# A change to a kernel

A Trainium2 kernel in raw Bass for eight cores. Each change is traced through the code before it is run; then its result is given, and at the end why.

## The inputs

From the reference program:

~~~python
kernel_name = 'mk_adaln_ffn_d2_seqx_r4_e9cbd0'
~~~

The reference program's inputs, by name, type and shape, before any split over the cores:

~~~text
x: float32 [64, 64, 1024]
cond_128: float32 [64, 128]
fside_S_0: float32 [64]
L0_cond_W0: float32 [128, 128]
L0_cond_b0: float32 [128]
L0_cond_W1: float32 [128, 128]
L0_cond_b1: float32 [128]
L0_cond_W2: float32 [128, 8]
L0_cond_b2: float32 [8]
L0_cond_weight: float32 [8, 64, 64, 1]
L0_cond_bias_k: float32 [8, 64]
L0_ffn_A: float32 [64, 16, 1024]
L0_ffn_B: float32 [64, 1024, 16]
L0_ffn_Wr: float32 [64, 1024]
L1_cond_weight: float32 [64, 16, 9]
L1_cond_c_weight: float32 [64, 128]
L1_ffn_qw: int32 [1024, 1024]
L1_ffn_sw: float32 []
L1_ffn_bias: float32 [1024]
~~~

## The kernel

This version passes the check below. Parts that the changes do not touch are left out, as marked.

~~~python
import numpy as np
import concourse.bass as bass
from concourse import mybir
from contextlib import ExitStack
NCORES = 8
def adaln_ffn_core(nc, x, xa, mlp, rowvec, mixk, wr, a1, an, b, q, conv_taps, sw, bias, out):
    f32, f32r, bf16, i32 = mybir.dt.float32, mybir.dt.float32r, mybir.dt.bfloat16, mybir.dt.int32
    ALU, ACT, AX = mybir.AluOpType, mybir.ActivationFunctionType, mybir.AxisListType
    P = 128
    T, _, L = x.shape
    NG, CG = 4, 16
    C = NG * CG
    BT = P // C
    NB = BT * T
    NK = rowvec.shape[1] // T - C // T
    ROWS = T * P
    E = HID = P
    LC = L // P
    KX = wr.shape[1] // LC
    JC = an.shape[0]
    R = JC * P // KX
    D = NO = L
    HALF = 512
    KH = JC // 2
    SCALING = 32.0 / R
    LOWEST = -3.4028234663852886e38
    PH = P // CG
    M = L // PH
    PAD = 4
    NQ = 2
    OG = C // NG
    assert M == P and PH * OG == P and BT == 2 and NB * C == ROWS == HALF and D == 2 * HALF and JC * P == 2 * HALF
    EMB, W0, B0, W1, B1, W2 = 0, NB, NB + HID, NB + HID + 1, NB + 2 * HID + 1, NB + 2 * HID + 2
    B2, FSIDE = 0, T * NK
    WK = 0
    CW = WK + C * NK
    OWN = CW + C
    DIAG = OWN + BT
    BIAS_K = DIAG + NK
    MIXK = BIAS_K + P
    with ExitStack() as ctx:
        base = -(-nc.sbuf_base // 64) * 64
        SIZE = {f32: 4, f32r: 4, i32: 4, bf16: 2}
        free = [base]
        def sb(name, shape, dt=f32, at=free):
            size = SIZE[dt]
            for n in shape[1:]:
                size *= n
            here = at[0]
            at[0] += -(-size // 32) * 32
            return nc.alloc_sbuf_tensor_at(name, shape, dt, offset=here)
# ... lines 52 to 54 left out
        NRAW = 4
# ... lines 56 to 81 left out
        NLATE = 3
# ... lines 83 to 122 left out
        agg_w = sb("agg_w", [P, T, P], f32, xb_at)
        prod = sb("prod", [P, 2, C, NK], f32, xb_at)
        assert xb_at[0] <= xb_end
        bias_hi = sb("bias_hi", [P, T, P], f32r, stage_at)
        ones_r = sb("ones_r", [P, P], f32r, stage_at)
        assert stage_at[0] <= stage_end
        mlp_sb = sb("mlp_sb", [P, NB + 2 * HID + 2 + NK], f32, early_at)
        mixk_sb = sb("mixk_sb", [P, MIXK], f32, early_at)
        rowvec_sb = sb("rowvec_sb", [1, T * NK + C], f32, early_at)
        h_mlp = sb("h_mlp", [HID, 2, NB], f32, early_at)
        h_own = sb("h_own", [HID, T, P], f32, early_at)
        ones = sb("ones", [P, P], f32, early_at)
        l_max = sb("l_max", [P, T], f32, early_at)
        l_sum = sb("l_sum", [P, T], f32, early_at)
        l_inv = sb("l_inv", [P, T], f32, early_at)
        l_exp = sb("l_exp", [P, T, NK], f32, early_at)
        att = sb("att", [P, T, NK], f32, early_at)
        att_diag = sb("att_diag", [P, T, NK], f32, early_at)
        att_own = sb("att_own", [P, T], f32, early_at)
        agg_sum = sb("agg_sum", [P, 2, C], f32, early_at)
        rsw = sb("rsw", [P, KX], f32, early_at)
        warm = sb("warm", [P, 1], f32, early_at)
        assert early_at[0] <= b_hi_end
        s_pre = sb("s_pre", [P, T, KX], f32, early2_at)
        s_all = sb("s_all", [P, T, KX], f32, early2_at)
        best = sb("best", [P, T, 2, 8], f32, early2_at)
        e_sum = sb("e_sum", [P, T], f32, early2_at)
        e_inv = sb("e_inv", [P, T], f32, early2_at)
        gates = sb("gates", [P, T, P // KX, KX], f32, early2_at)
        stack2 = sb("stack2", [P, KX], f32, early2_at)
        ctx_own = sb("ctx_own", [NB, C], f32, early2_at)
        filler = sb("filler", [P, HALF], bf16, early2_at)
        assert early2_at[0] <= b_lo_end
        s_cut = prod[:, 0, :, :].rearrange("p c k -> p (c k)")[:, 0:T * KX].rearrange("p (t k) -> p t k", k=KX)
        s_rest = prod[:, 1, :, :].rearrange("p c k -> p (c k)")[:, 0:T * KX].rearrange("p (t k) -> p t k", k=KX)
        s_exp = prod[:, 0, :, :].rearrange("p c k -> p (c k)")[:, T * KX:2 * T * KX].rearrange("p (t k) -> p t k", k=KX)
        ctx_rows = nc.dram_tensor("ctx_rows", [NB, C], f32, kind="Internal").ap()
        x1_phases = nc.dram_tensor("x1_phases", [T, PH, P, M], f32, kind="Internal").ap()
        ps = ctx.enter_context(nc.psum_tensor("ps", [P, 8, HALF], f32))
        P0 = (0, 1, 2, 3)
        SC_T, SMALL, AGG_B = 4, 5, 7
        MLP, LOGITS, CTX = 0, 2 * NB, 2 * NB + T * NK
        P1 = (6, 7, 0, 1)
        S_PRE, SC, G_T = 0, T * KX, 6
        MIX = ((2, 3, 4, 5), (6, 7, 0, 1), (6, 7, 0, 1), (6, 7, 0, 1))
        X1 = (2, 3)
        Z = (4, 6)
        Y = (0, 1)
        def sem(name):
            return ctx.enter_context(nc.semaphore(name))
        mlp_in, rowvec_in, mixk_in = sem("mlp_in"), sem("rowvec_in"), sem("mixk_in")
        x_in = [sem(f"x_in{t}") for t in range(T)]
        wr_in, taps_in, bias_in = sem("wr_in"), sem("taps_in"), sem("bias_in")
        raw_in = [sem(f"raw_in{i}") for i in range(len(slots))]
        zeroed, consts, stack_sb, filler_sb = sem("zeroed"), sem("consts"), sem("stack_sb"), sem("filler_sb")
        hid_ps, hid_sb, h_own_sb, logits_ps = sem("hid_ps"), sem("hid_sb"), sem("h_own_sb"), sem("logits_ps")
        soft, soft_exp, att_sb, att_own_sb = sem("soft"), sem("soft_exp"), sem("att_sb"), sem("att_own_sb")
        x_hi_sb, x_lo_sb, x_bf_sb = sem("x_hi_sb"), sem("x_lo_sb"), sem("x_bf_sb")
        a0_hi_sb, a1_hi_sb, a0_lo_sb, a1_lo_sb = sem("a0_hi_sb"), sem("a1_hi_sb"), sem("a0_lo_sb"), sem("a1_lo_sb")
        step_ps, p_ps, p_hi_sb, p_lo_sb = sem("step_ps"), sem("p_ps"), sem("p_hi_sb"), sem("p_lo_sb")
        mix_step, agg_w_sb, agg_hi_sb, agg_lo_sb = sem("mix_step"), sem("agg_w_sb"), sem("agg_hi_sb"), sem("agg_lo_sb")
        agg_bf_sb = sem("agg_bf_sb")
        ones_r_sb, bias_hi_sb, bias_lo_sb = sem("ones_r_sb"), sem("bias_hi_sb"), sem("bias_lo_sb")
        bias_terms_sb, agg_b_ps, agg_b_sb = sem("bias_terms_sb"), sem("agg_b_ps"), sem("agg_b_sb")
        ctx_ps, ctx_sb, ctx_out, ctx_in = sem("ctx_ps"), sem("ctx_sb"), sem("ctx_out"), sem("ctx_in")
        wr_hi_sb, wr_lo_sb, rsw_sb, rs_sb = sem("wr_hi_sb"), sem("wr_lo_sb"), sem("rsw_sb"), sem("rs_sb")
        sc_t_ps, sc_t_sb, s_pre_ps, s_pre_sb, sc_ps = (sem("sc_t_ps"), sem("sc_t_sb"), sem("s_pre_ps"), sem("s_pre_sb"),
# ... lines 190 to 193 left out
        taps_hi_sb, taps_lo_sb, taps_bf_sb = sem("taps_hi_sb"), sem("taps_lo_sb"), sem("taps_bf_sb")
        h_ps, h_lead, h_sum, hg_sb = sem("h_ps"), sem("h_lead"), sem("h_sum"), sem("hg_sb")
        hg_hi_sb, hg_lo_sb, hg_bf_sb = sem("hg_hi_sb"), sem("hg_lo_sb"), sem("hg_bf_sb")
        x1_ps, x1_ph_sb, x1_sb, x1_bias = sem("x1_ps"), sem("x1_ph_sb"), sem("x1_sb"), sem("x1_bias")
# ... lines 198 to 203 left out
        LOADS = [(("xa", 0), 4), (("xa", 1), 5), (("xa", 2), 6), (("xa", 3), 7), (("xa", 4), 8), (("xa", 5), 9),
                 (("xa", 6), 10), (("xa", 7), 0), (("a1", 0), 1), (("a1", 1), 2), (("a1", 2), 3), (("a1", 3), 4),
                 (("an", 0), 5), (("an", 1), 6), (("an", 2), 7), (("an", 3), 8),
                 (("an", 4), 0), (("an", 5), 1), (("an", 6), 2), (("an", 7), 3)]
# ... lines 208 to 210 left out
        ORDER = [load for load, _ in LOADS]
        SLOT = dict(LOADS)
        SOURCE = {"xa": xa, "a1": a1, "an": an, "b": b, "q": q}
        def users(which, n):
            place = ORDER.index((which, n))
            return [load for load in ORDER[:place] if SLOT[load] == SLOT[which, n]]
        def raw_of(which, n):
            return slots[SLOT[which, n]]
        def raw_arrived(which, n):
            return raw_in[SLOT[which, n]], 16 * (len(users(which, n)) + 1)
        def a_lo_of(c):
            return a_lo[:, c, :]
        def a1_raw(c):
            return raw_of("a1", c // 2)[:, c % 2 * HALF:(c % 2 + 1) * HALF]
        def pair(t, half):
            at = MIX[t][2 * half]
            return ps[:, at:at + 2, :].rearrange("p k n -> p (k n)").rearrange("p (c u n) -> p c u n", u=2, n=P)
        block = ctx.enter_context(nc.Block())
        @block.sync
        def _(sp):
            def raw_free(which, n):
                if which == "xa":
                    sp.wait_ge(x_lo_sb, n + 1)
                    sp.wait_ge(a0_lo_sb, n + 1)
                elif which == "a1":
                    sp.wait_ge(a1_lo_sb, 2 * n + 2)
                elif which == "an":
                    sp.wait_ge(rs_sb, n + 1)
                elif which == "b":
                    sp.wait_ge(b_lo_sb, n + 1)
                else:
                    sp.wait_ge(q_sb, n + 1)
            def load(which, n):
                if users(which, n):
                    raw_free(*users(which, n)[-1])
                slot = SLOT[which, n]
                dst = slots[slot][:, :]
                sp.dma_start(dst.bitcast(i32) if which == "q" else dst, SOURCE[which][n, :, :]).then_inc(raw_in[slot], 16)
            sp.dma_start(mlp_sb[:, :], mlp).then_inc(mlp_in, 16)
            load("xa", 0)
            sp.dma_start(rowvec_sb[:, :], rowvec).then_inc(rowvec_in, 16)
            load("xa", 1)
            load("xa", 2)
            sp.dma_start(mixk_sb[:, :], mixk).then_inc(mixk_in, 16)
            load("xa", 3)
            load("xa", 4)
            sp.dma_start(wr_raw[:, :, :].rearrange("p c k -> p (c k)"), wr).then_inc(wr_in, 16)
            for c in range(5, LC):
                load("xa", c)
            for n in range(LC // 2):
                load("a1", n)
            for n in range(4):
                load("an", n)
            for n in range(3):
                load("b", n)
            sp.wait_ge(ctx_sb, 1)
            sp.dma_start(ctx_rows, ctx_own[:, :]).then_inc(ctx_out, 16)
            for n in range(4, JC):
                load("an", n)
            sp.wait_ge(ctx_out, 16)
            for n in range(3, 7):
                load("b", n)
            sp.wait_ge(sc_t_ps, 1)
            sp.dma_start(xb[:, 0, :], x[0, :, :]).then_inc(x_in[0], 16)
# ... lines 275 to 279 left out
            sp.dma_start(xb[:, 2, :], x[2, :, :]).then_inc(x_in[2], 16)
            load("b", 7)
            sp.wait_ge(gates_sb, 1 + P // KX)
            sp.dma_start(xb[:, 3, :], x[3, :, :]).then_inc(x_in[3], 16)
            sp.dma_start(taps_raw[:, :, :, :].rearrange("p q g n -> p (q g n)"), conv_taps).then_inc(taps_in, 16)
            sp.dma_start(sw_bc[:, :], sw.broadcast_to([P, 1])).then_inc(bias_in, 16)
            sp.dma_start(bias_bc[:, :], bias.broadcast_to([P, NO])).then_inc(bias_in, 16)
            sp.dma_start(ctx_bc[:, :], ctx_rows.rearrange("(one b) o -> one (b o)", one=1)
                         .broadcast_to([P, NB * C])).then_inc(ctx_in, 16)
            for n in range(LC):
                load("q", n)
            def to_runs(t):
                sp.wait_ge(x1_ph_sb, 2 * (t + 1))
                sp.dma_start(x1_phases[t].rearrange("h r m -> r h m"), x1_ph[:, :, :]).then_inc(x1_phases_in[t], 16)
                if t == 0:
                    sp.wait_ge(runs_zeroed, 2)
                else:
                    sp.wait_ge(runs_lo_sb, BT * t)
                sp.wait_ge(x1_phases_in[t], 16)
                for lo, m0 in ((0, 1), (PAD, 0)):
                    sp.dma_start(runs[lo * CG:(lo + PAD) * CG, :, m0:m0 + M],
                                 x1_phases[t, PAD - lo:2 * PAD - lo, :, :].rearrange("h (c a) m -> (h c) a m", c=CG)).then_inc(runs_in[t], 16)
            def store(t):
                for h in range(2):
                    sp.wait_ge(y_sb, 2 * t + h + 1)
                    hs = slice(h * HALF, (h + 1) * HALF)
                    sp.dma_start(out[t, :, hs], xb[:, t, hs]).then_inc(y_out, 16)
# ... lines 307 to 312 left out
        def _(pool):
            pool.memset(ident[:, :], 0.0).then_inc(zeroed, 1)
            pool.wait_ge(zeroed, 1)
            pool.affine_select(out=ident[:, :], in_=ident[:, :], compare_op=ALU.not_equal, fill=1.0,
                               base=0, pattern=[[-1, P]], channel_multiplier=1).then_inc(consts, 1)
            pool.memset(ones[:, :], 1.0).then_inc(consts, 1)
            def hg_round(t, half):
                cs, ts = slice(half * KH, (half + 1) * KH), slice(t * P, (t + 1) * P)
                pool.wait_ge(hg_hi_sb, 2 * t + half + 1)
                pool.tensor_copy(hg_bf[:, cs, ts], hg_hi[:, cs, ts].bitcast(f32)).then_inc(hg_bf_sb, 1)
            def add_bias(t):
                pool.wait_ge(x1_sb, 2 * (t + 1))
                pool.tensor_tensor(xb[:, t, :], xb[:, t, :], bias_bc[:, :], ALU.add).then_inc(x1_bias, 1)
            pool.wait_ge(mixk_in, 16)
            pool.wait_ge(att_own_sb, 2)
            pool.tensor_tensor(bias_terms[:, :, :], mixk_sb[:, BIAS_K:BIAS_K + P].unsqueeze(1).broadcast_to([P, T, P]),
                               att_own[:, :].unsqueeze(2).broadcast_to([P, T, P]), ALU.mult).then_inc(bias_terms_sb, 1)
            pool.wait_ge(bias_in, 32)
            for t in range(T):
                for half in range(2):
                    hg_round(t, half)
                if t >= 1:
                    add_bias(t - 1)
            add_bias(T - 1)
        @block.scalar
        def _(act):
            act.wait_ge(consts, 1)
            act.activation(warm[:, :], ident[:, 0:1], ACT.Gelu)
            act.wait_ge(mlp_in, 16)
            for n, at in enumerate((B0, B1)):
                act.wait_ge(hid_ps, n + 1)
                act.activation(h_mlp[:, n, :], ps[:, SMALL, MLP + n * NB:MLP + (n + 1) * NB], ACT.Gelu,
                               bias=mlp_sb[:, at:at + 1]).then_inc(hid_sb, 1)
            def xa_lead(c):
                act.wait_ge(*raw_arrived("xa", c))
                act.activation(x_hi[:, c, :], raw_of("xa", c)[:, 0:ROWS], ACT.Copy).then_inc(x_hi_sb, 1)
                act.activation(a_hi[:, c, :], raw_of("xa", c)[:, ROWS:ROWS + HALF], ACT.Copy).then_inc(a0_hi_sb, 1)
                act.wait_ge(x_hi_sb, c + 1)
                act.activation(x_bf[:, c, :], x_hi[:, c, :].bitcast(f32), ACT.Copy).then_inc(x_bf_sb, 1)
            def a_lead(c):
                if c < LC - 1:
                    act.wait_ge(step_ps, c + 1)
                else:
                    act.wait_ge(p_ps, T)
                act.wait_ge(*raw_arrived("a1", c // 2))
                act.activation(a_hi[:, c, :], a1_raw(c), ACT.Copy).then_inc(a1_hi_sb, 1)
            def row_sum(n):
                act.wait_ge(*raw_arrived("an", n))
                act.activation(raw_of("an", n)[:, :], raw_of("an", n)[:, :], ACT.Copy,
                               accum_out=rs_t[:, n:n + 1]).then_inc(rs_sb, 1)
            def p_lead(half, t):
                act.wait_ge(p_ps, T * half + t + 1)
                act.activation(p_hi[:, t, half * HALF:(half + 1) * HALF], ps[:, (P0, P1)[half][t], :],
                               ACT.Copy).then_inc(p_hi_sb, 1)
            def agg_lead(t):
                act.wait_ge(agg_w_sb, t + 1)
                act.activation(agg_hl[:, t, 0, :], agg_w[:, t, :], ACT.Copy).then_inc(agg_hi_sb, 1)
                act.wait_ge(agg_hi_sb, t + 1)
                act.activation(agg_bf[:, t, :], agg_hl[:, t, 0, :].bitcast(f32), ACT.Copy).then_inc(agg_bf_sb, 1)
            def b_lead(n):
                act.wait_ge(*raw_arrived("b", n))
                if n == 0:
                    act.wait_ge(a1_lo_sb, LC)
                elif n <= 4:
                    act.wait_ge(rs_sb, n)
                if n >= JC - NLATE:
                    act.wait_ge(sc_ps, 1)
                act.activation(b_hi[:, n, :], raw_of("b", n)[:, :], ACT.Copy).then_inc(b_hi_sb, 1)
            def q_float(n):
                act.wait_ge(*raw_arrived("q", n))
                act.activation(q_hi[:, n, :], raw_of("q", n)[:, :].bitcast(i32), ACT.Copy).then_inc(q_sb, 1)
            def hg_lead(t, half):
                act.wait_ge(hg_sb, 2 * t + half + 1)
                act.activation(hg_hi[:, half * KH:(half + 1) * KH, t * P:(t + 1) * P], stage[:, half, :, :],
                               ACT.Copy).then_inc(hg_hi_sb, 1)
            def runs_lead(t):
                act.wait_ge(runs_in[t], 32)
                if t >= 1:
                    act.wait_ge(conv_ps, BT * t)
                for bt in range(BT):
                    gs = slice(bt * NG, (bt + 1) * NG)
                    act.activation(runs_hi[:, gs, :], runs[:, gs, :], ACT.Copy).then_inc(runs_hi_sb, 1)
            def z_lead(t):
                act.wait_ge(z_sb, BT * (t + 1))
                if t >= 2:
                    act.wait_ge(y_ps, 2 * (t - 1))
                for h in range(2):
                    hs = slice(h * PH // 2, (h + 1) * PH // 2)
                    act.activation(z_hi[t % 2][:, hs, :], z[:, hs, :], ACT.Copy).then_inc(z_hi_sb, 1)
            act.activation(warm[:, :], ident[:, 0:1], ACT.Exp)
            xa_lead(0)
            xa_lead(1)
            xa_lead(2)
            xa_lead(3)
            act.wait_ge(soft, 2)
            act.activation(l_exp[:, :, :], l_exp[:, :, :], ACT.Exp).then_inc(soft_exp, 1)
            xa_lead(4)
            act.wait_ge(wr_in, 16)
            act.activation(wr_parts[:, :, 0:KX], wr_raw[:, :, :], ACT.Copy).then_inc(wr_hi_sb, 1)
            xa_lead(5)
            xa_lead(6)
            act.wait_ge(ctx_ps, 1)
            act.activation(ctx_own[:, :], ps[0:NB, SMALL, CTX:CTX + C], ACT.Copy).then_inc(ctx_sb, 1)
            xa_lead(7)
            act.wait_ge(consts, 2)
            act.activation(ones_r[:, :], ones[:, :], ACT.Copy).then_inc(ones_r_sb, 1)
            act.wait_ge(bias_terms_sb, 1)
            act.activation(bias_hi[:, :, :], bias_terms[:, :, :], ACT.Copy).then_inc(bias_hi_sb, 1)
            a_lead(0)
            a_lead(1)
            a_lead(2)
            agg_lead(0)
            a_lead(3)
            a_lead(4)
            agg_lead(1)
            act.wait_ge(agg_b_ps, 1)
            act.activation(agg_b[:, :, :].rearrange("p t n -> p (t n)"), ps[:, AGG_B, :], ACT.Copy).then_inc(agg_b_sb, 1)
            a_lead(5)
            row_sum(0)
# ... lines 432 to 436 left out
            act.wait_ge(sc_t_ps, 1)
            act.activation(sc_t[:, :], ps[:, SC_T, :], ACT.Copy).then_inc(sc_t_sb, 1)
            row_sum(3)
            a_lead(7)
            for t in range(T):
                p_lead(0, t)
            b_lead(0)
            row_sum(4)
            row_sum(5)
            p_lead(1, 0)
            row_sum(6)
            act.wait_ge(gate_step, 2)
            act.activation(s_exp, s_exp, ACT.Exp).then_inc(gate_exp, 1)
            row_sum(7)
            b_lead(1)
            b_lead(2)
            p_lead(1, 1)
            b_lead(3)
            b_lead(4)
            b_lead(5)
            p_lead(1, 2)
            act.wait_ge(g_t_ps, 1)
            act.activation(g_t[:, :], ps[:, G_T, :], ACT.Copy).then_inc(g_t_sb, 1)
            b_lead(6)
            hg_lead(0, 0)
            hg_lead(0, 1)
            p_lead(1, 3)
            b_lead(7)
            hg_lead(1, 0)
            hg_lead(1, 1)
            act.wait_ge(b_lo_sb, JC)
            act.wait_ge(taps_in, 16)
            act.activation(taps[:, :, :, 0, :], taps_raw[:, :, :, :], ACT.Copy).then_inc(taps_hi_sb, 1)
            act.wait_ge(taps_hi_sb, 1)
            act.activation(taps_bf[:, :, :, :], taps[:, :, :, 0, :].bitcast(f32), ACT.Copy).then_inc(taps_bf_sb, 1)
            act.wait_ge(p_ps, 2 * T)
            act.wait_ge(h_ps, 8)
            for n in range(LC):
                q_float(n)
            hg_lead(2, 0)
            hg_lead(2, 1)
            hg_lead(3, 0)
            hg_lead(3, 1)
# ... lines 480 to 484 left out
        def _(dve):
            dve.memset(filler[:, :], 1.0).then_inc(filler_sb, 1)
            dve.wait_ge(consts, 1)
            dve.tensor_tensor(stack2[:, :], ident[:, 0:KX], ident[:, KX:2 * KX], ALU.add).then_inc(stack_sb, 1)
            def xa_rest(c):
                dve.wait_ge(x_hi_sb, c + 1)
                dve.tensor_tensor(x_lo[:, c, :], raw_of("xa", c)[:, 0:ROWS], x_hi[:, c, :].bitcast(f32),
                                  ALU.subtract).then_inc(x_lo_sb, 1)
                dve.wait_ge(a0_hi_sb, c + 1)
                dve.tensor_tensor(a_lo_of(c), raw_of("xa", c)[:, ROWS:ROWS + HALF], a_hi[:, c, :].bitcast(f32),
                                  ALU.subtract).then_inc(a0_lo_sb, 1)
            def a_rest(c):
                dve.wait_ge(a1_hi_sb, c + 1)
                dve.tensor_tensor(a_lo_of(c), a1_raw(c), a_hi[:, c, :].bitcast(f32), ALU.subtract).then_inc(a1_lo_sb, 1)
            def mix_terms(t):
                kernels = mixk_sb[:, WK:WK + C * NK].rearrange("p (o k) -> p o k", k=NK)
                dve.tensor_tensor(prod[:, t % 2, :, :], kernels, att[:, t, :].unsqueeze(1).broadcast_to([P, C, NK]),
                                  ALU.mult).then_inc(mix_step, 1)
            def mix_sum(t):
                dve.wait_ge(mix_step, 2 * t + 1)
                dve.tensor_reduce(agg_sum[:, t % 2, :], prod[:, t % 2, :, :], AX.X, ALU.add).then_inc(mix_step, 1)
                dve.wait_ge(mix_step, 2 * t + 2)
                dve.tensor_tensor(agg_w[:, t, :].rearrange("p (c b g) -> p c b g", b=BT, g=NG),
                                  agg_sum[:, t % 2, :].rearrange("p (c g) -> p c g", g=NG).unsqueeze(2).broadcast_to([P, CG, BT, NG]),
                                  mixk_sb[:, OWN:OWN + BT].unsqueeze(1).unsqueeze(3).broadcast_to([P, CG, BT, NG]),
                                  ALU.mult).then_inc(agg_w_sb, 1)
            def agg_rest(t):
                dve.wait_ge(agg_hi_sb, t + 1)
                dve.tensor_tensor(agg_hl[:, t, 1, :], agg_w[:, t, :], agg_hl[:, t, 0, :].bitcast(f32),
                                  ALU.subtract).then_inc(agg_lo_sb, 1)
            def p_rest(half, t):
                ks = slice(half * HALF, (half + 1) * HALF)
                dve.wait_ge(p_hi_sb, T * half + t + 1)
                dve.tensor_tensor(p_lo[:, t, ks], ps[:, (P0, P1)[half][t], :], p_hi[:, t, ks].bitcast(f32),
                                  ALU.subtract).then_inc(p_lo_sb, 1)
            def gated_sum(t):
                for half in range(2):
                    if t >= 1:
                        dve.wait_ge(hg_lo_sb, 2 * (t - 1) + half + 1)
                    dve.wait_ge(h_ps, 4 * t + 2 * half + 2)
                    for c in range(KH):
                        n = half * KH + c
                        last = dve.scalar_tensor_tensor(out=stage[:, half, c, :], in0=agg_b[:, t, :], scalar=rs_t[:, n:n + 1],
                                                        in1=pair(t, half)[:, c, 0, :], op0=ALU.mult, op1=ALU.add)
                    last.then_inc(h_lead, 1)
                for half in range(2):
                    dve.wait_ge(h_lead, 2 * t + half + 1)
                    dve.tensor_tensor(stage[:, half, :, :], pair(t, half)[:, :, 1, :], stage[:, half, :, :],
                                      ALU.add).then_inc(h_sum, 1)
            def gated(t):
                ts = slice(t * P, (t + 1) * P)
                for half in range(2):
                    dve.wait_ge(h_sum, 2 * t + half + 1)
                    dve.tensor_tensor(stage[:, half, :, :], stage[:, half, :, :],
                                      g_t[:, ts].unsqueeze(1).broadcast_to([P, KH, P]), ALU.mult).then_inc(hg_sb, 1)
            def hg_rest(t):
                for half in range(2):
                    cs, ts = slice(half * KH, (half + 1) * KH), slice(t * P, (t + 1) * P)
                    dve.wait_ge(hg_hi_sb, 2 * t + half + 1)
                    dve.tensor_tensor(hg_lo[:, cs, ts], stage[:, half, :, :], hg_hi[:, cs, ts].bitcast(f32),
                                      ALU.subtract).then_inc(hg_lo_sb, 1)
            def b_rest(n):
                dve.wait_ge(b_hi_sb, n + 1)
                if n == JC - NLATE:
                    dve.wait_ge(g_t_ps, 1)
                dve.tensor_tensor(b_lo[:, n, :], raw_of("b", n)[:, :], b_hi[:, n, :].bitcast(f32),
                                  ALU.subtract).then_inc(b_lo_sb, 1)
            def x1_half(t, h):
                xs = xb[:, t, h * HALF:(h + 1) * HALF]
                dve.wait_ge(x1_ps, 2 * t + h + 1)
                dve.wait_ge(x_in[t], 16)
                if t >= 1 and h == 0:
                    dve.wait_ge(x1_phases_in[t - 1], 16)
                dve.scalar_tensor_tensor(out=x1_ph[:, :, h * HALF // PH:(h + 1) * HALF // PH].rearrange("p h m -> p m h"),
                                         in0=ps[:, X1[h], :].rearrange("p (m h) -> p m h", h=PH), scalar=SCALING,
                                         in1=xs.rearrange("p (m h) -> p m h", h=PH),
                                         op0=ALU.mult, op1=ALU.add).then_inc(x1_ph_sb, 1)
                dve.scalar_tensor_tensor(out=xs, in0=ps[:, X1[h], :], scalar=SCALING, in1=xs,
                                         op0=ALU.mult, op1=ALU.add).then_inc(x1_sb, 1)
            def runs_rest(t):
                for bt in range(BT):
                    gs = slice(bt * NG, (bt + 1) * NG)
                    dve.wait_ge(runs_hi_sb, BT * t + bt + 1)
                    dve.tensor_tensor(runs_lo[:, gs, :], runs[:, gs, :], runs_hi[:, gs, :].bitcast(f32),
                                      ALU.subtract).then_inc(runs_lo_sb, 1)
# ... lines 570 to 581 left out
                    dve.wait_ge(z_step, n + 1)
                    dve.tensor_tensor(zs, parts[:, 1, :, :, :], zs, ALU.add).then_inc(z_sb, 1)
            def z_rest(t):
                for h in range(2):
                    hs = slice(h * PH // 2, (h + 1) * PH // 2)
                    dve.wait_ge(z_hi_sb, 2 * t + h + 1)
                    dve.tensor_tensor(z_lo[t % 2][:, hs, :], z[:, hs, :], z_hi[t % 2][:, hs, :].bitcast(f32),
                                      ALU.subtract).then_inc(z_lo_sb, 1)
            def result(t):
                dve.wait_ge(x1_bias, t + 1)
                for h in range(2):
                    xs = xb[:, t, h * HALF:(h + 1) * HALF]
                    dve.wait_ge(y_ps, 2 * t + h + 1)
                    dve.scalar_tensor_tensor(out=xs, in0=ps[:, Y[h], :], scalar=sw_bc[:, 0:1], in1=xs,
                                             op0=ALU.mult, op1=ALU.add).then_inc(y_sb, 1)
            dve.wait_ge(hid_sb, 2)
            for t in range(T):
                dve.tensor_copy(h_own[:, t, :].rearrange("p (c b g) -> p c b g", b=BT, g=NG),
                                h_mlp[:, 1, t * BT:(t + 1) * BT].unsqueeze(1).unsqueeze(3).broadcast_to([HID, CG, BT, NG])
                                ).then_inc(h_own_sb, 1)
            xa_rest(0)
            xa_rest(1)
            xa_rest(2)
            logits = ps[:, SMALL, LOGITS:LOGITS + T * NK].rearrange("p (t k) -> p t k", k=NK)
            dve.wait_ge(logits_ps, 1)
            dve.tensor_reduce(l_max[:, :], logits, AX.X, ALU.max).then_inc(soft, 1)
            dve.wait_ge(soft, 1)
            dve.tensor_tensor(l_exp[:, :, :], logits, l_max[:, :].unsqueeze(2).broadcast_to([P, T, NK]),
                              ALU.subtract).then_inc(soft, 1)
            xa_rest(3)
            xa_rest(4)
            dve.wait_ge(soft_exp, 1)
            dve.tensor_reduce(l_sum[:, :], l_exp[:, :, :], AX.X, ALU.add).then_inc(soft, 1)
            dve.wait_ge(soft, 3)
            dve.reciprocal(l_inv[:, :], l_sum[:, :]).then_inc(soft, 1)
            dve.wait_ge(soft, 4)
            dve.tensor_tensor(att[:, :, :], l_exp[:, :, :], l_inv[:, :].unsqueeze(2).broadcast_to([P, T, NK]),
                              ALU.mult).then_inc(att_sb, 1)
            dve.wait_ge(mixk_in, 16)
            dve.wait_ge(att_sb, 1)
            dve.tensor_tensor(att_diag[:, :, :], att[:, :, :],
                              mixk_sb[:, DIAG:DIAG + NK].unsqueeze(1).broadcast_to([P, T, NK]), ALU.mult).then_inc(att_own_sb, 1)
            xa_rest(5)
            dve.wait_ge(att_own_sb, 1)
            dve.tensor_reduce(att_own[:, :], att_diag[:, :, :], AX.X, ALU.add).then_inc(att_own_sb, 1)
            dve.wait_ge(wr_hi_sb, 1)
            dve.tensor_tensor(wr_parts[:, :, KX:2 * KX], wr_raw[:, :, :], wr_parts[:, :, 0:KX].bitcast(f32),
                              ALU.subtract).then_inc(wr_lo_sb, 1)
            xa_rest(6)
            mix_terms(0)
            xa_rest(7)
            mix_sum(0)
            mix_terms(1)
# ... lines 635 to 655 left out
            dve.wait_ge(s_pre_ps, 1)
            dve.tensor_copy(s_pre[:, :, :], ps[:, SMALL, S_PRE:S_PRE + T * KX].rearrange("p (t k) -> p t k", k=KX)).then_inc(s_pre_sb, 1)
            a_rest(7)
            p_rest(0, 2)
            p_rest(0, 3)
            b_rest(0)
            dve.wait_ge(sc_ps, 1)
            dve.tensor_copy(s_all[:, :, :], ps[:, SMALL, SC:SC + T * KX].rearrange("p (t k) -> p t k", k=KX)).then_inc(gate_step, 1)
            dve.wait_ge(gate_step, 1)
            for t in range(T):
                last = dve.max(best[:, t, 0, :], s_all[:, t, :])
            last.then_inc(gates_sb, 1)
            dve.wait_ge(gates_sb, 1)
            dve.tensor_tensor(s_exp, s_all[:, :, :], best[:, :, 0, 0:1].broadcast_to([P, T, KX]), ALU.subtract).then_inc(gate_step, 1)
            for t in range(T):
                last = dve.match_replace(s_cut[:, t, :], best[:, t, 0, :], s_all[:, t, :], LOWEST)
# ... lines 672 to 689 left out
            dve.wait_ge(gate_step, 8)
            for u in range(P // KX):
                dve.tensor_tensor(gates[:, :, u, :], s_exp, e_inv[:, :].unsqueeze(2).broadcast_to([P, T, KX]),
                                  ALU.mult).then_inc(gates_sb, 1)
            b_rest(1)
            p_rest(1, 1)
            dve.wait_ge(agg_b_sb, 1)
            dve.wait_ge(rs_sb, JC)
            gated_sum(0)
            b_rest(2)
            b_rest(3)
            p_rest(1, 2)
            dve.wait_ge(g_t_sb, 1)
            gated(0)
            hg_rest(0)
            b_rest(4)
            p_rest(1, 3)
            b_rest(5)
            b_rest(6)
            b_rest(7)
            gated_sum(1)
            gated(1)
            hg_rest(1)
            dve.wait_ge(taps_hi_sb, 1)
            dve.tensor_tensor(taps[:, :, :, 1, :], taps_raw[:, :, :, :], taps[:, :, :, 0, :].bitcast(f32),
                              ALU.subtract).then_inc(taps_lo_sb, 1)
            dve.wait_ge(taps_lo_sb, 1)
            dve.memset(runs[0:PAD * CG, :, 0:1], 0.0).then_inc(runs_zeroed, 1)
            dve.memset(runs[PAD * CG:P, :, M:M + 1], 0.0).then_inc(runs_zeroed, 1)
            dve.wait_ge(bias_in, 32)
            dve.wait_ge(ctx_in, 16)
            x1_half(0, 0)
            x1_half(0, 1)
# ... lines 723 to 751 left out
        def _(pe):
            def keep_clock(n):
                for _ in range(n):
                    pe.matmul(ps[:, P1[0], :], filler[:, 0:P], filler[:, :], start=True, stop=True)
            def hidden_part(bank, c, t, part, first, final):
                w, v = (x_hi, x_lo, x_bf)[part], a_lo_of(c) if part == 2 else a_hi[:, c, :]
                return pe.matmul(ps[:, bank, :], w[:, c, t * P:(t + 1) * P], v,
                                 start=(first and part == 0), stop=(final and part == 2))
            def step(c):
                for part in range(3):
                    if part == 0:
                        pe.wait_ge(a0_hi_sb, c + 1)
                    elif part == 1:
                        pe.wait_ge(x_lo_sb, c + 1)
                    else:
                        pe.wait_ge(x_bf_sb, c + 1)
                        pe.wait_ge(a0_lo_sb, c + 1)
                    for t in range(T):
                        last = hidden_part(P0[t], c, t, part, c == 0, c == LC - 1)
                        if c == LC - 1 and part == 2:
                            last.then_inc(p_ps, 1)
                if c < LC - 1:
                    last.then_inc(step_ps, 1)
            def rest_of(t, chunks):
                for c in chunks:
                    if t == 0:
                        pe.wait_ge(a1_lo_sb, c + 1)
                    for part in range(2):
                        hidden_part(P1[t], c, t, part, c == 0, False)
                for c in chunks:
                    last = hidden_part(P1[t], c, t, 2, False, c == LC - 1)
                if chunks[-1] == LC - 1:
                    last.then_inc(p_ps, 1)
            def scores_t(c):
                for part, v in enumerate((x_hi, x_lo)):
                    last = pe.matmul(ps[:, SC_T, :], wr_parts[:, c, :], v[:, c, :],
                                     start=(c == 0 and part == 0), stop=(c == LC - 1 and part == 1))
                if c == LC - 1:
                    last.then_inc(sc_t_ps, 1)
            def mixed(t):
                for n in range(JC):
                    at = n % 2 * 2 * P
                    bank = MIX[t][n // 2]
                    ks = slice(n * P, (n + 1) * P)
                    pe.matmul(ps[:, bank, at:at + 2 * P], p_hi[:, t, ks], agg_hl[:, t, :, :].rearrange("p u n -> p (u n)"),
                              start=True, stop=False)
                    last = pe.matmul(ps[:, bank, at:at + P], p_lo[:, t, ks], agg_bf[:, t, :], start=False, stop=True)
                    if n % 2 == 1:
                        last.then_inc(h_ps, 1)
            def project(t):
                ts = slice(t * P, (t + 1) * P)
                def lead(h, c):
                    hs = slice(h * HALF, (h + 1) * HALF)
                    pe.matmul(ps[:, X1[h], :], hg_hi[:, c, ts], b_hi[:, c, hs], start=(c == 0), stop=False)
                    pe.matmul(ps[:, X1[h], :], hg_lo[:, c, ts], b_hi[:, c, hs], start=False, stop=False)
                def rest(h, c):
                    hs = slice(h * HALF, (h + 1) * HALF)
                    return pe.matmul(ps[:, X1[h], :], hg_bf[:, c, ts], b_lo[:, c, hs], start=False, stop=(c == JC - 1))
                for h in range(2):
                    if t >= 1:
                        pe.wait_ge(x1_sb, 2 * (t - 1) + h + 1)
                    for c in range(JC):
                        if h == 0 and c % KH == 0:
                            pe.wait_ge(hg_lo_sb, 2 * t + c // KH + 1)
                        if h == 0 and t == 0:
                            pe.wait_ge(b_hi_sb, c + 1)
                        lead(h, c)
                    if t >= 1:
                        if h == 0:
                            pe.wait_ge(hg_bf_sb, 2 * t + 2)
                        for c in range(JC):
                            last = rest(h, c)
                        last.then_inc(x1_ps, 1)
                if t == 0:
                    pe.wait_ge(hg_bf_sb, 2)
                    for h in range(2):
                        for c in range(JC):
                            if h == 0:
                                pe.wait_ge(b_lo_sb, c + 1)
                            last = rest(h, c)
                        last.then_inc(x1_ps, 1)
            def convolve(t):
                for bt in range(BT):
# ... lines 835 to 837 left out
                    def lead(g, s):
                        at = g % 2 * 2 * P
                        return pe.matmul(ps[:, Z[bt] + g // 2, at:at + 2 * P], runs_hi[:, bt * NG + g, s:s + M],
                                         taps[:, s, g, :, :].rearrange("p u n -> p (u n)"), start=(s == 0), stop=(s == NQ - 1))
                    def rest(g, s):
                        at = g % 2 * 2 * P
                        pe.matmul(ps[:, Z[bt] + g // 2, at:at + P], runs_lo[:, bt * NG + g, s:s + M], taps_bf[:, s, g, :],
                                  start=False, stop=False)
                    for pair_of in ((0, 2), (1, 3)):
                        for g in pair_of:
# ... lines 848 to 852 left out
                            last = lead(g, 1)
                    last.then_inc(conv_ps, 1)
            def quantized(t):
                for h in range(2):
                    hs = slice(h * HALF, (h + 1) * HALF)
                    if t >= 1:
                        pe.wait_ge(y_sb, 2 * (t - 1) + h + 1)
                    for c in range(LC):
                        if h == 0 and c % (LC // 2) == 0:
                            pe.wait_ge(z_lo_sb, 2 * t + c // (LC // 2) + 1)
                        for part, w in enumerate((z_hi[t % 2], z_lo[t % 2])):
                            last = pe.matmul(ps[:, Y[h], :], w[:, c, :], q_hi[:, c, hs],
                                             start=(c == 0 and part == 0), stop=(c == LC - 1 and part == 1))
                    last.then_inc(y_ps, 1)
            pe.wait_ge(filler_sb, 1)
            keep_clock(5)
            pe.wait_ge(mlp_in, 16)
            pe.matmul(ps[:, SMALL, MLP:MLP + NB], mlp_sb[:, W0:W0 + HID], mlp_sb[:, EMB:EMB + NB], start=True, stop=True).then_inc(hid_ps, 1)
            pe.wait_ge(hid_sb, 1)
            pe.matmul(ps[:, SMALL, MLP + NB:MLP + 2 * NB], mlp_sb[:, W1:W1 + HID], h_mlp[:, 0, :], start=True, stop=True).then_inc(hid_ps, 1)
            keep_clock(6)
            step(0)
            step(1)
            pe.wait_ge(consts, 2)
            pe.wait_ge(rowvec_in, 16)
            pe.wait_ge(hid_sb, 2)
            pe.matmul(ps[:, SMALL, LOGITS:LOGITS + T * NK], ones[0:1, :], rowvec_sb[:, B2:B2 + T * NK], start=True, stop=False)
            for t in range(T):
                at = LOGITS + t * NK
                pe.wait_ge(h_own_sb, t + 1)
                last = pe.matmul(ps[:, SMALL, at:at + NK], h_own[:, t, :], mlp_sb[:, W2:W2 + NK], start=False, stop=(t == T - 1))
            last.then_inc(logits_ps, 1)
            step(2)
            step(3)
            pe.wait_ge(mixk_in, 16)
            pe.matmul(ps[0:NB, SMALL, CTX:CTX + C], mlp_sb[:, EMB:EMB + NB], mixk_sb[:, CW:CW + C], start=True, stop=False)
            pe.matmul(ps[0:NB, SMALL, CTX:CTX + C], ones[0:1, 0:NB], rowvec_sb[:, FSIDE:FSIDE + C], start=False, stop=True).then_inc(ctx_ps, 1)
            step(4)
            step(5)
            pe.wait_ge(ones_r_sb, 1)
            pe.wait_ge(bias_hi_sb, 1)
            pe.matmul(ps[:, AGG_B, :], ones_r[:, :], bias_hi[:, :, :].rearrange("p t n -> p (t n)"), start=True, stop=False)
            pe.wait_ge(bias_lo_sb, 1)
            pe.matmul(ps[:, AGG_B, :], ones_r[:, :], bias_lo[:, :, :].rearrange("p t n -> p (t n)"),
                      start=False, stop=True).then_inc(agg_b_ps, 1)
            pe.wait_ge(wr_lo_sb, 1)
            for c in range(4):
                scores_t(c)
            step(6)
            for c in range(4, LC):
                pe.wait_ge(x_lo_sb, c + 1)
                scores_t(c)
            step(7)
            pe.wait_ge(stack_sb, 1)
            pe.wait_ge(sc_t_sb, 1)
            pe.wait_ge(hid_sb, 2)
            pe.wait_ge(soft, 2)
            pe.wait_ge(ctx_sb, 1)
            for t in range(T):
                last = pe.matmul(ps[:, SMALL, S_PRE + t * KX:S_PRE + (t + 1) * KX], sc_t[:, t * P:(t + 1) * P], stack2[:, :], start=True, stop=True)
            last.then_inc(s_pre_ps, 1)
            rest_of(0, range(0, LC // 2))
            pe.wait_ge(agg_b_sb, 1)
            pe.wait_ge(rsw_sb, 1)
            pe.wait_ge(s_pre_sb, 1)
            pe.wait_ge(agg_w_sb, T)
            for t in range(T):
                at = SC + t * KX
                pe.matmul(ps[:, SMALL, at:at + KX], agg_w[:, t, :], s_pre[:, t, :], start=True, stop=False)
                last = pe.matmul(ps[:, SMALL, at:at + KX], agg_b[:, t, :], rsw[:, :], start=False, stop=True)
            last.then_inc(sc_ps, 1)
            rest_of(0, range(LC // 2, LC))
            rest_of(1, range(LC))
            pe.wait_ge(agg_lo_sb, T)
            pe.wait_ge(agg_bf_sb, T)
            pe.wait_ge(p_lo_sb, T + 1)
            pe.wait_ge(gate_step, 1)
            mixed(0)
            rest_of(2, range(LC))
            pe.wait_ge(gates_sb, 1 + P // KX)
            for t in range(T):
                last = pe.transpose(ps[:, G_T, t * P:(t + 1) * P], gates[:, t, :, :].rearrange("p u k -> p (u k)"), ident[:, :])
            last.then_inc(g_t_ps, 1)
            rest_of(3, range(LC))
            pe.wait_ge(g_t_sb, 1)
            pe.wait_ge(p_lo_sb, 2 * T)
            mixed(1)
            project(0)
            pe.wait_ge(h_sum, 4)
            mixed(2)
            project(1)
            pe.wait_ge(h_sum, 6)
            mixed(3)
            project(2)
            pe.wait_ge(taps_lo_sb, 1)
            pe.wait_ge(taps_bf_sb, 1)
            pe.wait_ge(h_sum, 8)
            convolve(0)
            project(3)
            convolve(1)
            pe.wait_ge(q_sb, LC)
            quantized(0)
            convolve(2)
            quantized(1)
            convolve(3)
            quantized(2)
            quantized(3)
def kernel(x, cond_128, fside_S_0, L0_cond_W0, L0_cond_b0, L0_cond_W1, L0_cond_b1, L0_cond_W2, L0_cond_b2,
# ... lines 961 to 964 left out
    P = 128
    x = np.asarray(x)
    batches, C, L = x.shape
    NB = batches // NCORES
    T = NB * C // P
    LC = L // P
    cond = np.asarray(cond_128)
    A, B, Wr, q = np.asarray(L0_ffn_A), np.asarray(L0_ffn_B), np.asarray(L0_ffn_Wr), np.asarray(L1_ffn_qw)
    KX, R, D = A.shape
    JC = KX * R // P
    NK = L0_cond_bias_k.shape[0]
    HALF = JC * P // 2
    an = A.transpose(1, 0, 2).reshape(JC * P, L)
    at = an.reshape(2, HALF, LC, P).transpose(0, 2, 3, 1)
    a1 = at[1].reshape(LC // 2, 2, P, HALF).transpose(0, 2, 1, 3).reshape(LC // 2, P, 2 * HALF)
    b = B.transpose(2, 0, 1).reshape(JC, P, D)
    wr = Wr.reshape(KX, LC, P).transpose(2, 1, 0).reshape(P, LC * KX)
    PH = L // P
    qt = q.reshape(q.shape[0], P, PH).transpose(2, 1, 0)
    w = np.asarray(L1_cond_weight)
    CO, CG, TAPS = w.shape
    NG, BT = C // CG, P // C
    wk = np.asarray(L0_cond_weight).reshape(NK, NG, CG, NG, CG).transpose(4, 3, 2, 1, 0)
    wk = np.broadcast_to(wk[:, None], (CG, BT, NG, CG, NG, NK)).reshape(P, C * NK)
    own = np.zeros((CG, BT, NG, BT), np.float32)
# ... lines 990 to 998 left out
    rowvec = np.concatenate([np.tile(np.asarray(L0_cond_b2), T), np.asarray(fside_S_0)])[None, :]
# ... lines 1000 to 1008 left out
    for core in range(NCORES):
# ... lines 1010 to 1013 left out
        xa = np.concatenate([rows.T.reshape(LC, P, T * P), at[0]], 2)
# ... lines 1015 to 1017 left out
    aps = {name: nc.dram_tensor(name, v.shape, mybir.dt.from_np(v.dtype), kind="ExternalInput").ap()
           for name, v in inputs[0].items()}
    out = nc.dram_tensor("out", (T, P, L), mybir.dt.float32, kind="ExternalOutput").ap()
# ... lines 1021 to 1024 left out
~~~

## The check

Each version is built for the chip and then run in the instruction-level simulator with its race detector on. The run must end, and the outputs must be finite and agree with the reference within bounds. A version can fail by a data race, a semaphore race, a deadlock, NaN or inf, wrong values, a read of memory that it has not written, or a refusal by the build. The simulator fills memory that was never written with NaN and refuses most reads of bytes that still belong to an earlier tile.

## Change 1, to the kernel above

~~~diff
--- before.py
+++ after.py
@@ -161,9 +161,9 @@
         ps = ctx.enter_context(nc.psum_tensor("ps", [P, 8, HALF], f32))
         P0 = (0, 1, 2, 3)
         SC_T, SMALL, AGG_B = 4, 5, 7
-        MLP, LOGITS, CTX = 0, 2 * NB, 2 * NB + T * NK
-        P1 = (6, 7, 0, 1)
-        S_PRE, SC, G_T = 0, T * KX, 6
+        MLP, LOGITS = 0, 2 * NB
+        P1 = (6, 7, 0, 4)
+        S_PRE, SC, G_T = 0, T * KX, 1
         MIX = ((2, 3, 4, 5), (6, 7, 0, 1), (6, 7, 0, 1), (6, 7, 0, 1))
         X1 = (2, 3)
         Z = (4, 6)
@@ -246,10 +246,10 @@
                 slot = SLOT[which, n]
                 dst = slots[slot][:, :]
                 sp.dma_start(dst.bitcast(i32) if which == "q" else dst, SOURCE[which][n, :, :]).then_inc(raw_in[slot], 16)
+            load("xa", 0)
             sp.dma_start(mlp_sb[:, :], mlp).then_inc(mlp_in, 16)
-            load("xa", 0)
+            load("xa", 1)
             sp.dma_start(rowvec_sb[:, :], rowvec).then_inc(rowvec_in, 16)
-            load("xa", 1)
             load("xa", 2)
             sp.dma_start(mixk_sb[:, :], mixk).then_inc(mixk_in, 16)
             load("xa", 3)
@@ -338,11 +338,11 @@
         def _(act):
             act.wait_ge(consts, 1)
             act.activation(warm[:, :], ident[:, 0:1], ACT.Gelu)
-            act.wait_ge(mlp_in, 16)
-            for n, at in enumerate((B0, B1)):
+            def hidden(n):
+                act.wait_ge(mlp_in, 16)
                 act.wait_ge(hid_ps, n + 1)
                 act.activation(h_mlp[:, n, :], ps[:, SMALL, MLP + n * NB:MLP + (n + 1) * NB], ACT.Gelu,
-                               bias=mlp_sb[:, at:at + 1]).then_inc(hid_sb, 1)
+                               bias=mlp_sb[:, (B0, B1)[n]:(B0, B1)[n] + 1]).then_inc(hid_sb, 1)
             def xa_lead(c):
                 act.wait_ge(*raw_arrived("xa", c))
                 act.activation(x_hi[:, c, :], raw_of("xa", c)[:, 0:ROWS], ACT.Copy).then_inc(x_hi_sb, 1)
@@ -399,10 +399,12 @@
                 for h in range(2):
                     hs = slice(h * PH // 2, (h + 1) * PH // 2)
                     act.activation(z_hi[t % 2][:, hs, :], z[:, hs, :], ACT.Copy).then_inc(z_hi_sb, 1)
+            xa_lead(0)
+            hidden(0)
+            xa_lead(1)
+            hidden(1)
+            xa_lead(2)
             act.activation(warm[:, :], ident[:, 0:1], ACT.Exp)
-            xa_lead(0)
-            xa_lead(1)
-            xa_lead(2)
             xa_lead(3)
             act.wait_ge(soft, 2)
             act.activation(l_exp[:, :, :], l_exp[:, :, :], ACT.Exp).then_inc(soft_exp, 1)
@@ -412,7 +414,7 @@
             xa_lead(5)
             xa_lead(6)
             act.wait_ge(ctx_ps, 1)
-            act.activation(ctx_own[:, :], ps[0:NB, SMALL, CTX:CTX + C], ACT.Copy).then_inc(ctx_sb, 1)
+            act.activation(ctx_own[:, :], ps[0:NB, P1[0], 0:C], ACT.Copy).then_inc(ctx_sb, 1)
             xa_lead(7)
             act.wait_ge(consts, 2)
             act.activation(ones_r[:, :], ones[:, :], ACT.Copy).then_inc(ones_r_sb, 1)
@@ -460,8 +462,8 @@
             b_lead(6)
             hg_lead(0, 0)
             hg_lead(0, 1)
+            b_lead(7)
             p_lead(1, 3)
-            b_lead(7)
             hg_lead(1, 0)
             hg_lead(1, 1)
             act.wait_ge(b_lo_sb, JC)
@@ -594,21 +596,21 @@
                     dve.wait_ge(y_ps, 2 * t + h + 1)
                     dve.scalar_tensor_tensor(out=xs, in0=ps[:, Y[h], :], scalar=sw_bc[:, 0:1], in1=xs,
                                              op0=ALU.mult, op1=ALU.add).then_inc(y_sb, 1)
+            xa_rest(0)
+            xa_rest(1)
             dve.wait_ge(hid_sb, 2)
             for t in range(T):
                 dve.tensor_copy(h_own[:, t, :].rearrange("p (c b g) -> p c b g", b=BT, g=NG),
                                 h_mlp[:, 1, t * BT:(t + 1) * BT].unsqueeze(1).unsqueeze(3).broadcast_to([HID, CG, BT, NG])
                                 ).then_inc(h_own_sb, 1)
-            xa_rest(0)
-            xa_rest(1)
             xa_rest(2)
+            xa_rest(3)
             logits = ps[:, SMALL, LOGITS:LOGITS + T * NK].rearrange("p (t k) -> p t k", k=NK)
             dve.wait_ge(logits_ps, 1)
             dve.tensor_reduce(l_max[:, :], logits, AX.X, ALU.max).then_inc(soft, 1)
             dve.wait_ge(soft, 1)
             dve.tensor_tensor(l_exp[:, :, :], logits, l_max[:, :].unsqueeze(2).broadcast_to([P, T, NK]),
                               ALU.subtract).then_inc(soft, 1)
-            xa_rest(3)
             xa_rest(4)
             dve.wait_ge(soft_exp, 1)
             dve.tensor_reduce(l_sum[:, :], l_exp[:, :, :], AX.X, ALU.add).then_inc(soft, 1)
@@ -703,8 +705,8 @@
             gated(0)
             hg_rest(0)
             b_rest(4)
+            b_rest(5)
             p_rest(1, 3)
-            b_rest(5)
             b_rest(6)
             b_rest(7)
             gated_sum(1)
@@ -865,14 +867,14 @@
                                              start=(c == 0 and part == 0), stop=(c == LC - 1 and part == 1))
                     last.then_inc(y_ps, 1)
             pe.wait_ge(filler_sb, 1)
-            keep_clock(5)
+            keep_clock(9)
+            step(0)
             pe.wait_ge(mlp_in, 16)
             pe.matmul(ps[:, SMALL, MLP:MLP + NB], mlp_sb[:, W0:W0 + HID], mlp_sb[:, EMB:EMB + NB], start=True, stop=True).then_inc(hid_ps, 1)
+            step(1)
             pe.wait_ge(hid_sb, 1)
             pe.matmul(ps[:, SMALL, MLP + NB:MLP + 2 * NB], mlp_sb[:, W1:W1 + HID], h_mlp[:, 0, :], start=True, stop=True).then_inc(hid_ps, 1)
-            keep_clock(6)
-            step(0)
-            step(1)
+            step(2)
             pe.wait_ge(consts, 2)
             pe.wait_ge(rowvec_in, 16)
             pe.wait_ge(hid_sb, 2)
@@ -882,11 +884,10 @@
                 pe.wait_ge(h_own_sb, t + 1)
                 last = pe.matmul(ps[:, SMALL, at:at + NK], h_own[:, t, :], mlp_sb[:, W2:W2 + NK], start=False, stop=(t == T - 1))
             last.then_inc(logits_ps, 1)
-            step(2)
             step(3)
             pe.wait_ge(mixk_in, 16)
-            pe.matmul(ps[0:NB, SMALL, CTX:CTX + C], mlp_sb[:, EMB:EMB + NB], mixk_sb[:, CW:CW + C], start=True, stop=False)
-            pe.matmul(ps[0:NB, SMALL, CTX:CTX + C], ones[0:1, 0:NB], rowvec_sb[:, FSIDE:FSIDE + C], start=False, stop=True).then_inc(ctx_ps, 1)
+            pe.matmul(ps[0:NB, P1[0], 0:C], mlp_sb[:, EMB:EMB + NB], mixk_sb[:, CW:CW + C], start=True, stop=False)
+            pe.matmul(ps[0:NB, P1[0], 0:C], ones[0:1, 0:NB], rowvec_sb[:, FSIDE:FSIDE + C], start=False, stop=True).then_inc(ctx_ps, 1)
             step(4)
             step(5)
             pe.wait_ge(ones_r_sb, 1)
@@ -933,12 +934,15 @@
             for t in range(T):
                 last = pe.transpose(ps[:, G_T, t * P:(t + 1) * P], gates[:, t, :, :].rearrange("p u k -> p (u k)"), ident[:, :])
             last.then_inc(g_t_ps, 1)
-            rest_of(3, range(LC))
+            pe.wait_ge(h_sum, 2)
+            rest_of(3, range(0, LC // 2))
             pe.wait_ge(g_t_sb, 1)
-            pe.wait_ge(p_lo_sb, 2 * T)
+            pe.wait_ge(p_lo_sb, T + 3)
             mixed(1)
+            rest_of(3, range(LC // 2, LC))
             project(0)
             pe.wait_ge(h_sum, 4)
+            pe.wait_ge(p_lo_sb, 2 * T)
             mixed(2)
             project(1)
             pe.wait_ge(h_sum, 6)
~~~

### Trace

1. Hunks in order, with T=4, NB=8, C=64, LC=JC=8, KX=16 (SCALING aside).
 - Constants: CTX is removed, P1 becomes banks (6,7,0,4), G_T moves from bank 6 to bank 1.
 - sync: `load("xa",0)` precedes the mlp DMA, and xa1 precedes rowvec.
 - scalar: the hidden loop becomes `hidden(n)`, interleaved with xa_lead; the Exp warm-up follows xa_lead(2); ctx_own reads bank 6, columns 0:64; b_lead(7) precedes p_lead(1,3).
 - vector: xa_rest(0), (1) precede h_own; xa_rest(3) precedes the logits; b_rest(5) precedes p_rest(1,3).
 - tensor: keep_clock(9); the hidden matmuls fall between steps 0, 1 and 2; the logits follow step(2); the CTX matmuls go to bank 6; rest_of(3) is split around mixed(1), with new waits h_sum 2 and p_lo_sb 7, and p_lo_sb 8 now comes before mixed(2).

2. Name check. The printed uses of CTX are the two matmuls and the ctx_own copy, and all are rewritten as `P1[0], 0:C`. Lines 198 to 203 and a few others are not shown, and nothing is claimed of them. P1, a tuple in the enclosing function, is defined before use.

3. DMA order. xa0 to xa6 use slots 4 to 10 and xa7 uses slot 0, so none has an earlier user. Each DMA has its own semaphore, or its slot's semaphore with one increment by then. Swapping the issues changes no count.

4. Does the new start deadlock? Queues:
 - ACT: xa_lead(0), hidden(0), xa_lead(1), hidden(1), xa_lead(2), Exp, xa_lead(3), wait soft 2.
 - DVE: xa_rest(0), xa_rest(1), wait hid_sb 2, four h_own copies, xa_rest(2), xa_rest(3), wait logits_ps.
 - PE: step(0), hidden matmul 0, step(1), wait hid_sb 1, hidden matmul 1, step(2), logits.
 
 step(0) needs a0_hi_sb 1, x_lo_sb 1, x_bf_sb 1, a0_lo_sb 1; xa_lead(0) and xa_rest(0) give these and wait on no PE work. Then hid_ps 1 frees hidden(0). step(1) needs the second pair, which DVE makes before its hid_sb wait. hid_ps 2 frees hidden(1), hid_sb reaches 2, and DVE copies h_own. step(2) needs xa_lead(2), behind hidden(1), and xa_rest(2), behind hid_sb 2: both reachable. xa_rest(3) needs xa_lead(3), which lies ahead of ACT's `act.wait_ge(soft, 2)`. The logits then pass and soft reaches 2. No cycle.

5. Bank 5 at the start. Hidden matmul 1 writes it only after `pe.wait_ge(hid_sb, 1)`, so ACT's read of result 0 has ended. The logits follow `pe.wait_ge(hid_sb, 2)`. After the logits, the next PE write to bank 5 is S_PRE, behind soft 2, the second DVE read. The CTX matmuls used to share this bank; they no longer touch it.

6. CTX in bank 6. Earlier writers there are the nine keep_clock matmuls, on the same engine, where MATMULs start and complete in program order. The first CTX matmul has start=True, so it clears the bits on its quadrant, and the second accumulates. ACT waits ctx_ps 1 and reads `ps[0:NB, P1[0], 0:C]`: 8 partitions by 64 columns, exactly what was written. Could rest_of(0), also in bank 6, overwrite it or collide? It stands after `pe.wait_ge(ctx_sb, 1)`, the increment on that ACT read. Closed.

7. Transposes into bank 1. Its earlier content is P0[1], read by p_lead(0,1) and p_rest(0,1). PE has waited `p_lo_sb >= T + 1` = 5 before mixed(0), and p_lo_sb counts in DVE order with each p_rest behind its p_hi_sb, so both readers are done. mixed(0) uses banks 2 to 5, rest_of(2) bank 0. Bank 1 is free. The ACT copy uses G_T, so it reads bank 1 behind g_t_ps.

8. rest_of(3) in bank 4. The tenants are SC_T, then mixed(0)'s half 1 (banks 4, 5). gated_sum(0) reads half 1 in the scalar_tensor_tensor loop and again in the add, which waits h_lead 2 and raises h_sum to 2. `pe.wait_ge(h_sum, 2)` follows both reads. SC_T was read before sc_t_sb, waited earlier.
 Does DVE reach h_sum 2 without rest_of(3)? It needs p_rest(1,1) from rest_of(1), agg_b_sb, rs_sb 8 and h_ps 4 from mixed(0); every one lies ahead on PE, and ACT does row_sum(7) before b_lead(1). Yes.

9. The split accumulation. First call, c=0..3: start=True only at c=0, part 0; then parts 0 and 1 for each c, part 2 for each c. `chunks[-1]` is 3, so p_ps does not move. Second call, c=4..7: start=False throughout, stop at c=7, p_ps becomes 8. Between them mixed(1) issues start=True in banks 6, 7, 0, 1. By the Trainium skill's page on PSUM, a first matmul clears bits only in its own 2 KiB bank and the quadrants it writes, so bank 4's partial sum stays.

10. mixed(1) with the weaker wait. p_rest order gives counts (0,0..3)=4, (1,0)=5, (1,1)=6, (1,2)=7, (1,3)=8. It reads p_hi and p_lo of t=1, both halves: count 6. It overwrites bank 6 (freed at 5), bank 7 (at 6), bank 0 (at 7) and bank 1 (freed by g_t_sb 1). T+3 = 7 covers all; P1[3] is no longer in this set. mixed(2) waits 8 and h_sum 4, and mixed(3) reads t=3 behind it. convolve's bank 4 comes later still.

11. Deadlock in the middle. PE at mixed(1) needs g_t_sb and p_lo_sb 7. ACT reaches g_t after p_lead(1,2), which needs rest_of(2). DVE does b_rest(2), b_rest(3), p_rest(1,2), giving 7, before waiting g_t_sb. mixed(1) and the second half then run and p_ps is 8. ACT: b_lead(6), hg_lead(0,0), hg_lead(0,1), b_lead(7), p_lead(1,3). DVE: gated(0), hg_rest(0), b_rest(4), b_rest(5), p_rest(1,3).
 b_lead(7) needs its raw load. Had that load waited for b_lo_sb 7, the moved order would close a ring, since b_rest(6) is behind p_rest(1,3). The slot of b7 is in unprinted lines 208 to 210. The printed issue puts b0 to b2 much earlier, with b3 to b6 together before it, so reuse of an early slot is plausible, not shown. No printed wait forms a ring. project(0) needs b_hi_sb 8, hg_lo_sb 2, hg_bf_sb 2 and b_lo_sb 8, all ahead of gated_sum(1).

12. Lost ordering. b_lead(7) and b_rest(5) used to follow p_ps 8, hence the last read of the x and a operands. Do b_hi[7] or b_lo[5] overlay these? The printed guards are sc_ps for n>=5 in b_lead and g_t_ps at n=5 in b_rest, and the early buffers end within b_hi_end and b_lo_end. Those guards match the last uses of rsw (score matmuls) and gates (transposes); filler, stack2 and s_pre are read before. ctx_own's DMA ends at ctx_out, awaited before the b3 load, and b_lead(5) and so b_rest(5) follow later loads. b_lead(6), of the same group, ran before p_lead(1,3) already. q_float keeps an explicit `p_ps, 2 * T`. hg_lead(1,·) still follows p_lead(1,3).

13. h_ps 8 formerly implied rest_of(3) complete. Its printed waiters: gated_sum(1), after p_rest(1,3) on DVE, and the q_float block with its own p_ps wait. Neither relies on the old implication.

14. Weighing. No certain or possible fault appears. The riskiest new access is the write of rest_of(3) into bank 4 with its sum held open across mixed(1); `pe.wait_ge(h_sum, 2)` and the disjoint banks of MIX[1] close it. What remains is unseen: the slot of b7 and the overlays. The forecast is a pass.

Verdict before the run: it passes the check (chance of passing: 88 in 100).

### Result

The version passed the check.

## Why change 1 passed

A near version failed with a data race:

~~~text
PsumBankConflict: PSUM bank conflict (core 0): DVE READ(ps) and the earlier PE WRITE(ps) both use PSUM bank 5, partitions 0-31, and nothing orders them: the earlier instruction is PE instruction #65 and engine DVE is only synchronized with PE instructions through #52.
Prior Instruction I-1024 :  PE Matmult wait:S[mixk_in]>=16 out=[dt.float32@ps_set+2608:[[4096, 8], [1, 64]]] in=[dt.float32@mixk_sb_108_set+512:[[714, 128], [1, 64]], dt.float32@mlp_sb_107_set:[[274, 128], [1, 8]]] start_tensor_calc=True stop_tensor_calc=False tile_size=(128, 32) tile_position=(0, 0) 
[cut]
~~~

From that version to this one:

~~~diff
--- before.py
+++ after.py
@@ -162,5 +162,5 @@
         P0 = (0, 1, 2, 3)
         SC_T, SMALL, AGG_B = 4, 5, 7
-        MLP, LOGITS, CTX = 0, 2 * NB, 2 * NB + T * NK
+        MLP, LOGITS = 0, 2 * NB
         P1 = (6, 7, 0, 4)
         S_PRE, SC, G_T = 0, T * KX, 1
@@ -415,5 +415,5 @@
             xa_lead(6)
             act.wait_ge(ctx_ps, 1)
-            act.activation(ctx_own[:, :], ps[0:NB, SMALL, CTX:CTX + C], ACT.Copy).then_inc(ctx_sb, 1)
+            act.activation(ctx_own[:, :], ps[0:NB, P1[0], 0:C], ACT.Copy).then_inc(ctx_sb, 1)
             xa_lead(7)
             act.wait_ge(consts, 2)
@@ -887,6 +887,6 @@
             step(3)
             pe.wait_ge(mixk_in, 16)
-            pe.matmul(ps[0:NB, SMALL, CTX:CTX + C], mlp_sb[:, EMB:EMB + NB], mixk_sb[:, CW:CW + C], start=True, stop=False)
-            pe.matmul(ps[0:NB, SMALL, CTX:CTX + C], ones[0:1, 0:NB], rowvec_sb[:, FSIDE:FSIDE + C], start=False, stop=True).then_inc(ctx_ps, 1)
+            pe.matmul(ps[0:NB, P1[0], 0:C], mlp_sb[:, EMB:EMB + NB], mixk_sb[:, CW:CW + C], start=True, stop=False)
+            pe.matmul(ps[0:NB, P1[0], 0:C], ones[0:1, 0:NB], rowvec_sb[:, FSIDE:FSIDE + C], start=False, stop=True).then_inc(ctx_ps, 1)
             step(4)
             step(5)
~~~

The change could most easily have broken in PSUM bank 5, between the vector engine's two logits reads and the CTX matmuls.

Before the change, vector ran both reads, then `xa_rest(3)`. PE ran `step(3)` before CTX. That step waits `x_lo_sb` and `a0_lo_sb` at 4, counts which only `xa_rest(3)` supplies. So the reads were done before CTX wrote bank 5. No wait named the reads.

The change puts `xa_rest(3)` ahead of the reads, so `step(3)` no longer proves them finished. `step(4)` would, through `xa_rest(4)`, but it comes after CTX.

The near version had these orders and kept CTX in `SMALL`. Its message names the write: offset 2608 = 5 × 512 + 48, which is bank 5, columns 48 to 111, partitions 0 to 7. The logits are columns 16 to 47 of the same bank. Which logits read it was is cut off. Counted from the printed code, PE instruction #52 is the last logits matmul, which raises `logits_ps`, and #65 is the first CTX matmul.

The deciding rule, in the message and in the Trainium skill's PSUM page, is that two engines conflict by bank and quadrant even at disjoint columns.

The passing version writes `ps[0:NB, P1[0], 0:C]`, bank 6. The scalar read there waits `ctx_ps` 1, and `rest_of(0)` comes after PE's `ctx_sb` wait. The next PE write to bank 5 is S_PRE, behind `pe.wait_ge(soft, 2)`.

On a chip. No chip run of this version is shown, and a pass in the simulator leaves that open.

The trace in hindsight. The forecast was right. Steps 5 and 6 decide it: CTX is off bank 5, S_PRE waits `soft` 2, and bank 6 is guarded. They never say that moving `xa_rest(3)` removed the order which `step(3)` gave, so the sharpest risk was avoided in the account without being seen.

Step 1 is false in "KX=16". `wr_parts[:, c, :]` holds 2·KX columns and its product fills all 128 partitions of `ps[:, SC_T, :]`, so KX is 64 and `P // KX` is 2. No later finding uses it.

Steps 11 and 12 leaned on left-out lines for the slot of b7 and the overlays. The pass settles both doubts for the simulator only.

To carry over. When a vector block moves ahead of PSUM reads, check whether a later PE write to that bank was ordered only through that block's semaphore. If so, it needs a wait that covers those reads, or another bank or quadrant, even where the columns are disjoint.
